# A change to a kernel

A Trainium2 kernel in raw Bass. Each change is traced through the code before it is run; then its result is given, and at the end why.

## The inputs

From the reference program:

~~~python
kernel_name = 'mk_xattn_seq_d2_seqx_r8_a2e3fc'
~~~

The reference program's inputs, by name, type and shape:

~~~text
x: float32 [4, 256, 256]
ctx_2048: float32 [4, 64, 256]
mask_Bx1xSxS2_ff0: float32 [4, 1, 256, 64]
L0_xattn_Wq: float32 [256, 256]
L0_xattn_bq: float32 [256]
L0_xattn_Wk: float32 [256, 64]
L0_xattn_bk: float32 [64]
L0_xattn_Wv: float32 [256, 64]
L0_xattn_bv: float32 [64]
L0_xattn_Wo: float32 [256, 256]
L0_xattn_bo: float32 [256]
L0_xattn_gamma: float32 [256]
L0_xattn_beta: float32 [256]
L1_xattn_ln1_scale: float32 [256]
L1_xattn_ln1_offset: float32 [256]
L1_xattn_wq1: float32 [256, 2048]
L1_xattn_bq1: float32 [2048]
L1_xattn_wk1: float32 [256, 2048]
L1_xattn_bk1: float32 [2048]
L1_xattn_wv1: float32 [256, 2048]
L1_xattn_bv1: float32 [2048]
L1_xattn_wo1: float32 [2048, 256]
L1_xattn_bo1: float32 [256]
L1_xattn_bias_k1: float32 [1, 1, 16, 128]
L1_xattn_bias_v1: float32 [1, 1, 16, 128]
L1_xattn_ln2_scale: float32 [256]
L1_xattn_ln2_offset: float32 [256]
L1_xattn_wq2: float32 [256, 2048]
L1_xattn_bq2: float32 [2048]
L1_xattn_wk2: float32 [256, 2048]
L1_xattn_bk2: float32 [2048]
L1_xattn_wv2: float32 [256, 2048]
L1_xattn_bv2: float32 [2048]
L1_xattn_wo2: float32 [2048, 256]
L1_xattn_bo2: float32 [256]
L1_xattn_bias_k2: float32 [1, 1, 16, 128]
L1_xattn_bias_v2: float32 [1, 1, 16, 128]
L1_xattn_ln_mlp_scale: float32 [256]
L1_xattn_ln_mlp_offset: float32 [256]
L1_xattn_w_fc1: float32 [256, 1024]
L1_xattn_b_fc1: float32 [1024]
L1_xattn_w_fc2: float32 [1024, 256]
L1_xattn_b_fc2: float32 [256]
~~~

## The kernel

This version passes the check below. Parts that the changes do not touch are left out, as marked.

~~~python
from contextlib import ExitStack
from functools import partial
import concourse.bass as bass
from concourse import mybir
F32, F32R = mybir.dt.float32, mybir.dt.float32r
ALU = mybir.AluOpType
ACT = mybir.ActivationFunctionType
AX_X = mybir.AxisListType.X
P = 128
B, S, S2, D = 4, 256, 64, 256
DC = D // P
TILES = B * S // P
# ... lines 13 to 20 left out
LAYERS, H, K = 2, 16, 128
HP = H // 2
KEYS = S2 + 1
CK = B * S2
SLOTS = 4
F = 1024
FC = F // P
# ... lines 28 to 31 left out
W_MAT = W_BV
# ... lines 33 to 37 left out
SPLIT_FROM = H + SLOTS
SCALE0, SCALE1 = HD ** -0.5, K ** -0.5
N_FILLS = 8
WARM_UPS = 12
def some(n):
    return not (isinstance(n, int) and n <= 0)
def kv_of(t):
    return t[:, 0:W_MAT].rearrange("p (a c) -> p a c", a=2)[:, :, 0:D]
# ... lines 46 to 51 left out
def build(nc, x_tok, xT_d, ctxT_d, mask_d, w0_d, cols0_d, rows_d, heads_d, bo_d, ln_d, fc1_d, bfc1_d, fc2_d,
          blockmask_d, ident_d, out_d):
    with ExitStack() as ctx:
# ... lines 55 to 58 left out
        def over(name, shape, where, skip=0, dtype=F32R):
            return nc.alloc_sbuf_tensor_at(name, shape, dtype, offset=place[where] + 4 * skip)
        def pb(name, shape):
            return ctx.enter_context(nc.psum_tensor(name, shape, F32))
        def sem(name):
            return ctx.enter_context(nc.semaphore(name))
# ... lines 65 to 68 left out
        X = sb("X", [P, TILES, D])
        ctxT = sb("ctxT", [P, DC, CK])
# ... lines 71 to 79 left out
        mask = sb("mask", [P, TILES, S2])
# ... lines 81 to 87 left out
        kT0 = sb("kT0", [P, DC, CK])
        kblk = sb("kblk", [P, DC, HT, S2])
        vblk = sb("vblk", [P, B, KVH, CT])
        qT0 = sb("qT0", [P, DC, S])
        scores_sb = sb("scores_sb", [P, 2, NH * S2])
# ... lines 93 to 101 left out
        ring = [sb(f"ring{w}", [P, W_MAT]) for w in range(SLOTS)]
        hcols = sb("hcols", [P, LAYERS * H, HEAD_COLS])
        kv_cols = sb("kv_cols", [P, 2, LAYERS * H])
        bq_now = sb("bq_now", [P, SLOTS])
        kT = sb("kT", [P, SLOTS, CK])
        vT = sb("vT", [P, SLOTS, CK])
        AC = sb("AC", [P, DC + 1, B, H, S2])
        VW = sb("VW", [P, B, HP, D])
# ... lines 110 to 112 left out
        xn = [sb(f"xn{i}", [P, D]) for i in range(2)] + [over("xn2", [P, D], "oT0", 0, F32), over("xn3", [P, D], "y0", 0, F32)]
        hT = [over(f"hT{i}", [P, DC, P], "qT0", i * DC * P, F32) for i in range(2)]
        sx = sb("sx", [P, H, KEYS])
        pxm = sb("pxm", [P, 2, H * KEYS])
        vo0 = over("vo0", [P, 4, P], "pxm", H * KEYS + HP * S2, F32)
        vblk_now = over("vblk_now", [P, KVH, CT], "pxm", HP * KEYS, F32)
        px = pxm[:, 0, :].rearrange("p (h t) -> p h t", t=KEYS)
        pm = pxm[:, 1, 0:H * S2].rearrange("p (h t) -> p h t", t=S2)
        mx = sb("mx", [P, H])
        sm = sb("sm", [P, H])
        rs = sb("rs", [P, H])
        pT = pT0[:, 0:HP, :]
        fc1 = sb("fc1", [P, DC, F])
        first_xn = xn[0:2] + [over(f"first_xn{j}", [P, D], "fc1", j * D, F32) for j in range(2)]
        bfc1 = sb("bfc1", [P, FC])
        fc2 = over("fc2", [P, FC, D], "kT0", 0, F32)
        fc1h, fc1l = over("fc1h", [P, DC, F], "scores_sb"), over("fc1l", [P, DC, F], "fc1")
# ... lines 130 to 135 stand in the diff
        GELUS = 4
        gelu = over("gelu", [P, GELUS, HALF * P], "AC", FC * HALF * P, F32)
        s_banks = pb("s_banks", [P, 4, 512])
        bank4 = pb("bank4", [P, 512])
        bank5 = pb("bank5", [P, 512])
        bank6 = pb("bank6", [P, 512])
        bank7 = pb("bank7", [P, 512])
        s0_ps = s_banks[:, 0:RT, :]
        pT0_ps = bank4[:, :]
# ... lines 145 to 161 left out
        def kT_ps(layer, w):
            return kT_bank[layer][:, w % 2 * CK:w % 2 * CK + CK]
        def vT_ps(layer, w):
            return vT_bank[layer][:, w % 2 * CK:w % 2 * CK + CK]
        def ac_ps(layer, w):
            return ac_bank[layer][w % 2].rearrange("p (c t) -> p c t", c=DC)
        def vw_ps(layer, w):
            return vw_bank[layer][w % 2].rearrange("p (b d) -> p b d", b=2)
        def bqk_ps(layer, w):
            return bqk_bank[layer][:, w % 2 * CK:w % 2 * CK + CK]
# ... lines 172 to 178 left out
        ident_in, bv_in, ln_in = (sem(n) for n in ("ident_in", "bv_in", "ln_in"))
        ctx_in, w0_in, w0v_in, x_in, xt0_in, xt_in, mask_in, const_in, rows_in, mlp_in = (
            sem(n) for n in ("ctx_in", "w0_in", "w0v_in", "x_in", "xt0_in", "xt_in", "mask_in", "const_in", "rows_in", "mlp_in"))
        out_done = sem("out_done")
        fills = sem("fills")
        wkrep_done = sem("wkrep_done")
        ln_stats, ln_mv, ln_eps, ln_rstd, ln_done = (
            sem(n) for n in ("ln_stats", "ln_mv", "ln_eps", "ln_rstd", "ln_done"))
        bqs_done, kT0_mm, kT0_out, v0_mm, v0_out, q0_mm, q0_out, kblk_done = (
            sem(n) for n in ("bqs_done", "kT0_mm", "kT0_out", "v0_mm", "v0_out", "q0_mm", "q0_out", "kblk_done"))
        s0_mm, sc0_done, mx0_done, sub0_done, exp0_done = (
            sem(n) for n in ("s0_mm", "sc0_done", "mx0_done", "sub0_done", "exp0_done"))
        vblk_now_done, vo0_out, pT0_mm, pT0_out, pv0_mm, o0_mm, rden0_done, o0_done, oT0_mm, oT0_out, wo0_mm, y0_done = (
            sem(n) for n in ("vblk_now_done", "vo0_out", "pT0_mm", "pT0_out", "pv0_mm", "o0_mm", "rden0_done", "o0_done", "oT0_mm", "oT0_out",
                             "wo0_mm", "y0_done"))
        xbo_done, z1_done, x1_done = (sem(n) for n in ("xbo_done", "z1_done", "x1_done"))
        w_in = [sem(f"w_in{w}") for w in range(SLOTS)]
        bo_in, hcols0_in, hcols1_in, hcols2_in = (sem(n) for n in ("bo_in", "hcols0_in", "hcols1_in", "hcols2_in"))
        head_of_row_done = sem("head_of_row_done")
        kv_cols_done = sem("kv_cols_done")
# ... lines 199 to 201 left out
        kT_mm, kT_out, vT_mm, vT_out, ac_mm, ac_out, bqk_mm, bqk_out = (
            sem(n) for n in ("kT_mm", "kT_out", "vT_mm", "vT_out", "ac_mm", "ac_out", "bqk_mm", "bqk_out"))
        headcols = sem("headcols")
        vw_mm, vw_even_out, vw_odd_out = (sem(n) for n in ("vw_mm", "vw_even_out", "vw_odd_out"))
        bias_added, out_bias_mm, out_bias_done, xbias_done = (
            sem(n) for n in ("bias_added", "out_bias_mm", "out_bias_done", "xbias_done"))
        hT_mm, hT_out, s_mm, sx_done, mx_done, sub_done, exp_done, sm_done, rs_done, pm_done = (
            sem(n) for n in ("hT_mm", "hT_out", "s_mm", "sx_done", "mx_done", "sub_done", "exp_done", "sm_done",
                             "rs_done", "pm_done"))
        half_mm, half_sx, half_mx, half_sub, half_exp, half_sm, half_rs, half_pm = (
            sem(n) for n in ("half_mm", "half_sx", "half_mx", "half_sub", "half_exp", "half_sm", "half_rs", "half_pm"))
        pT_mm, pT_out, o_mm, x_done = (sem(n) for n in ("pT_mm", "pT_out", "o_mm", "x_done"))
        hTm_mm, hTm_out, g_mm, g_out, y_mm, y_done = (
            sem(n) for n in ("hTm_mm", "hTm_out", "g_mm", "g_out", "y_mm", "y_done"))
# ... lines 216 to 221 stand in the diff
        def fc_quarter(q):
            if q < DC:
                return fc1l[:, q], fc1[:, q], fc1h[:, q]
            at = slice((q - DC) * FC // 2, (q - DC + 1) * FC // 2)
            return fc2l[:, at], fc2[:, at], fc2h[:, at]
        block = ctx.enter_context(nc.Block())
        ROUNDS = LAYERS * H // SLOTS
        HEADS0 = H
        @block.sync
        def _(sp):
            sp.dma_start(ctxT[:], ctxT_d).then_inc(ctx_in, 16)
            sp.dma_start(w0[:, :, 0:D + KVH * HD], w0_d[:, :, 0:D + KVH * HD]).then_inc(w0_in, 16)
            sp.dma_start(ring[0][:], heads_d[0, :, 0:W_MAT]).then_inc(w_in[0], 16)
# ... lines 235 to 238 left out
            sp.dma_start(ring[1][:], heads_d[1, :, 0:W_MAT]).then_inc(w_in[1], 16)
            for w in range(2, SLOTS):
                sp.dma_start(ring[w][:], heads_d[w, :, 0:W_MAT]).then_inc(w_in[w], 16)
# ... lines 242 to 252 left out
            with sp.Fori(1, H // SLOTS + 1) as r:
                for w in range(SLOTS):
                    sp.wait_ge(vw_mm, SLOTS * (r - 1) + w + 1)
                    sp.wait_ge(bias_added, SLOTS * (r - 1) + w + 1)
                    sp.dma_start(ring[w][:], heads_d[bass.ds(SLOTS * r + w, 1), :, 0:W_MAT].rearrange('a p c -> p (a c)'))\
                        .then_inc(w_in[w], 16)
            sp.wait_ge(hT_mm, HALF)
            sp.dma_start(fc1[:], fc1_d).then_inc(mlp_in, 16)
# ... lines 261 to 263 left out
            def keys_values(h):
                w = h % SLOTS
                if h < SPLIT_FROM + SLOTS:
                    sp.wait_ge(vT_mm, h - SLOTS + 1)
                else:
                    sp.wait_ge(w_lo, h - SLOTS - SPLIT_FROM + 1)
                sp.dma_start(kv_of(ring[w]), kv_of(heads_d[h, :, 0:W_MAT])).then_inc(kv_in[w], 16)
            def query_out(h):
                w = h % SLOTS
                sp.wait_ge(vw_mm, h - SLOTS + 1)
                sp.wait_ge(bias_added, h - SLOTS + 1)
                sp.dma_start(qo_of(ring[w]), qo_of(heads_d[h, :, 0:W_MAT])).then_inc(w_in[w], 16)
# ... lines 276 to 286 left out
        def _(pool):
# ... lines 288 to 292 left out
            pool.memset(sx[:, :, S2:KEYS], 0.0).then_inc(fills, 1)
            pool.wait_ge(fills, 6)
            pool.memset(vblk[0:S2, :, :, 2 * HD:2 * HD + 1], 1.0).then_inc(fills, 1)
            pool.wait_ge(fills, 7)
            pool.memset(vblk[S2:P, :, :, 2 * HD + 1:2 * HD + 2], 1.0).then_inc(fills, 1)
            pool.wait_ge(fills, N_FILLS)
            def key_blocks(b):
                pool.wait_ge(s0_mm, 2 * b)
                for c in range(DC):
                    pool.tensor_tensor(
                        kblk[:, c], kT0[:, c, bass.ds(b * S2, S2)].unsqueeze(1).to_broadcast([P, HT, S2]),
                        head_of_row[:, :].unsqueeze(2).to_broadcast([P, HT, S2]), ALU.mult).then_inc(kblk_done, 1)
            def values_of(b):
                if some(b):
# ... lines 307 to 323 left out
            def x_plus_bo(i):
                at = X[:, bass.ds(i, 1), :].rearrange("p a d -> p (a d)")
                pool.tensor_tensor(at, at, rows[:, 0:D], ALU.add).then_inc(xbo_done, 1)
# ... lines 327 to 359 left out
            def x_plus_bias(n, layer):
                pool.wait_ge(ln_done, ln_of1(n) + 1)
                at = X[:, bass.ds(n - layer * TILES, 1), :].rearrange("p a d -> p (a d)")
                pool.tensor_tensor(at, at, bo_rows[:, layer, :], ALU.add).then_inc(xbias_done, 1)
            def columns_of(first, n, layer):
                at = slice(first, first + n)
                diagonal = first * (HEAD_COLS + 1) - layer * H
                bias_v = hcols_flat[:, diagonal:diagonal + (n - 1) * (HEAD_COLS + 1) + 1:HEAD_COLS + 1]
                def column(j):
                    return hcols[:, at, j:j + 1].rearrange("p h c -> p (h c)")
                pool.tensor_tensor(kv_cols[:, C_K, at], column(C_BK), column(C_BIAS_K), ALU.subtract)                    .then_inc(kv_cols_done, 1)
                pool.tensor_tensor(kv_cols[:, C_V, at], column(C_BV), bias_v, ALU.subtract).then_inc(kv_cols_done, 1)
# ... lines 372 to 398 left out
            with pool.Fori(SLOTS + 1, LAYERS * SLOTS) as r:
# ... lines 400 to 409 left out
            def hTm_low(i):
                pool.wait_ge(hTm_hi, i + 1)
                at = slice(i * P, (i + 1) * P)
                pool.tensor_tensor(hTml[:, :, at], hTm[i % 2], hTmh[:, :, at].bitcast(F32), ALU.subtract)\
# ... lines 414 to 427 left out
        def _(act):
# ... lines 429 to 435 left out
            for c in range(DC):
                act.wait_ge(kT0_mm, c + 1)
                nc.scalar.activation(kT0[:, c], s_banks[:, c, 0:CK], ACT.Identity,
                                     bias=cols0[:, DC + c:DC + c + 1]).then_inc(kT0_out, 1)
            def q_out(b):
                if some(b):
# ... lines 442 to 446 left out
            def exp0(i, p, c):
                act.wait_ge(sub0_done, DC * i + c + 1)
                x = sc0[p][:, c * RT * HT * S2:(c + 1) * RT * HT * S2]
                nc.scalar.activation(x, x, ACT.Exp).then_inc(exp0_done, 1)
            def pT0_copy(i, g):
                act.wait_ge(pT0_mm, 4 * i + g + 1)
                if g == 0 and some(i):
                    act.wait_ge(pv0_mm, i)
                nc.scalar.copy(pT0[:, 4 * g:4 * g + 4], pT0_ps.rearrange("p (j t) -> p j t", j=4))\
                    .then_inc(pT0_out, 1)
            def vo0_copy(i):
                act.wait_ge(pv0_mm, i + 1)
                nc.scalar.copy(vo0[:], vo0_ps.rearrange("p (j t) -> p j t", j=4)).then_inc(vo0_out, 1)
            def oT0_copy(i, ps=oT0_ps):
                act.wait_ge(oT0_mm, i + 1)
                nc.scalar.copy(oT0[:], ps.rearrange("p (c t) -> p c t", c=DC)).then_inc(oT0_out, 1)
            def kT_copies(h, w, layer=0):
                act.wait_ge(kT_mm, h + 2)
                for j in range(2):
                    nc.scalar.activation(kT[:, w + j], kT_ps(layer, w + j), ACT.Identity,
                                         bias=kv_cols[:, C_K, bass.ds(h + j, 1)]).then_inc(kT_out, 1)
            def vT_copies(h, w, layer=0):
                act.wait_ge(vT_mm, h + 2)
                for j in range(2):
                    nc.scalar.activation(vT[:, w + j], vT_ps(layer, w + j), ACT.Identity,
                                         bias=kv_cols[:, C_V, bass.ds(h + j, 1)]).then_inc(vT_out, 1)
            def ac_copy(h, hh, w, layer=0):
                act.wait_ge(ac_mm, h + 1)
                nc.scalar.copy(AC[:, 0:DC, :, hh, :].rearrange("p c b a t -> p c b (a t)"),
                               ac_ps(layer, w).rearrange("p c (b t) -> p c b t", b=B)).then_inc(ac_out, 1)
            def bqk_copy(k, hh, layer=0):
                act.wait_ge(bqk_mm, k + 1)
                nc.scalar.copy(AC[:, DC, :, hh, :], bqk_bank[layer].rearrange("p (h b t) -> p b h t", h=2, b=B))\
# ... lines 480 to 482 left out
                nc.scalar.activation(px[:, 0:HP], px[:, 0:HP], ACT.Exp, scale=SCALE1).then_inc(half_exp, 1)
            def vw_odd(h, hp, w, layer=0):
                act.wait_ge(vw_mm, h + 1)
                rows_to = slice(S2 * (w % 2), S2 * (w % 2) + S2)
                nc.scalar.copy(VW[rows_to, 1::2, hp, :].rearrange("p b a d -> p b (a d)"), vw_ps(layer, w)[S2:P])\
                    .then_inc(vw_odd_out, 1)
            def hT_out_of(ps, n, p, layer):
                at = 4 * layer
                for c in range(DC):
# ... lines 492 to 497 stand in the diff
                h1, h2 = SLOTS * b + w1, SLOTS * b + w2
                hp = bass.ds(i, 1)
                next_tile = not (last and p == 1)
                kT_copies(h1, w1)
                pT0_copy(i, 0)
                vT_copies(h1, w1)
                oT0_copy(i - 1)
# ... lines 505 to 510 stand in the diff
                    for n in range(2):
# ... lines 512 to 524 stand in the diff
                    q_out(b + 1)
                vo0_copy(i)
                bqk_copy(i, bass.ds(h1, 2))
                if next_tile:
                    exp0(i + 1, 1 - p, 0)
                else:
                    vw_odd(h1, hp, w1, 2)
                    vw_odd(h2, hp, w2, 2)
            act.wait_ge(bqs_done, 1)
            for c in range(DC):
# ... lines 535 to 538 left out
            kT_copies(0, 0, 2)
            exp0(0, 0, 0)
            vT_copies(0, 0, 2)
            ac_copy(0, bass.ds(0, 1), 0)
            pT0_copy(0, 0)
            vw_odd(0, bass.ds(0, 1), 0)
            pT0_copy(0, 1)
            exp0(0, 0, 1)
            pT0_copy(0, 2)
# ... lines 548 to 553 stand in the diff
            exp0(1, 1, 0)
            act.wait_ge(kv_cols_done, 4)
            tile0(0, 1)
            with act.Fori(1, B - 1) as b:
                tile0(b, 0)
                tile0(b, 1)
            tile0(B - 1, 0, last=True)
            tile0(B - 1, 1, last=True)
            def hT_copies(n, p, layer):
# ... lines 563 to 568 left out
            def pT_copy(n, g):
                act.wait_ge(pT_mm, 2 * n + g + 1)
                if g == 0 and some(n):
                    act.wait_ge(o_mm, n)
                nc.scalar.copy(pT[:, 4 * g:4 * g + 4], pT_ps[g][:, :].rearrange("p (j t) -> p j t", j=4))\
                    .then_inc(pT_out, 1)
            def hTm_copies(i):
                act.wait_ge(hTm_mm, i + 2)
                at = 4 * LAYERS
                for t in range(i, i + 2):
                    if t >= 2:
                        act.wait_ge(hTm_lo, t - 1)
                    for c in range(DC):
                        nc.scalar.activation(hTm[t % 2][:, c], hTm_ps[t][:, c * P:(c + 1) * P],
                                             ACT.Identity, bias=ln_all[:, at + DC + c:at + DC + c + 1],
                                             scale=ln_all[:, at + c:at + c + 1]).then_inc(hTm_out, 1)
                    act.wait_ge(hTm_out, DC * (t + 1))
                    nc.scalar.copy(hTmh[:, :, t * P:(t + 1) * P], hTm[t % 2]).then_inc(hTm_hi, 1)
            def fc_high(q):
                act.wait_ge(mlp_in, 48)
                low, w, high = fc_quarter(q)
                nc.scalar.copy(high, w).then_inc(fc_hi, 1)
# ... lines 591 to 621 left out
            def pair1(k, at, w, last=False, high=None):
                h, hp = 2 * k, bass.ds(at, 1)
                after = (w + 2) % SLOTS
                ac_copy(h, bass.ds(2 * at, 1), w, 1)
                if not last:
                    vw_odd(h, hp, w, 1)
                    kT_copies(h + 2, after, 1)
                if high:
                    high(h + SLOTS, w)
                ac_copy(h + 1, bass.ds(2 * at + 1, 1), w + 1, 1)
                if not last:
                    vw_odd(h + 1, hp, w + 1, 1)
                    vT_copies(h + 2, after, 1)
                if high:
                    high(h + SLOTS + 1, w + 1)
                bqk_copy(k, bass.ds(2 * at, 2), 1)
                if last:
                    for j in range(2):
                        vw_odd(h + j, hp, w + j, 1)
            def high(h, w):
                act.wait_ge(kv_in[w], 4 * (h - w) - 4 * SPLIT_FROM + 16)
                act.wait_ge(vT_mm, h - SLOTS + 1)
                nc.scalar.copy(wh[:, w // 2, w % 2], kv_of(ring[w])).then_inc(w_hi, 1)
            vT_copies(H, 0, 1)
            act.wait_ge(o_mm, TILES)
            nc.scalar.copy(ctxTh[:], ctxT[:]).then_inc(ctx_hi, 1)
            fc_high(3)
            with act.Fori(SLOTS, LAYERS * SLOTS - 1) as r:
# ... lines 650 to 666 left out
        def _(dve):
# ... lines 668 to 677 left out
            for c in range(DC):
                dve.wait_ge(kT0_out, c + 1)
                nc.vector.tensor_tensor(
                    kblk[:, c], kT0[:, c, 0:S2].unsqueeze(1).to_broadcast([P, HT, S2]),
                    head_of_row[:, :].unsqueeze(2).to_broadcast([P, HT, S2]), ALU.mult).then_inc(kblk_done, 1)
            def tile_of(i):
                return X[:, bass.ds(i, 1), :].rearrange("p a d -> p (a d)")
            def ln_moments(x, n):
                if some(n):
# ... lines 687 to 691 left out
            def ln_normal(out, x, n):
                dve.wait_ge(ln_rstd, n + 1)
                nc.vector.tensor_scalar(out, x, mv[:, 0:1], rstd[:], ALU.subtract, ALU.mult).then_inc(ln_done, 1)
# ... lines 695 to 706 left out
            def batch_normal(k):
                first, n = BATCHES[k]
                dve.wait_ge(m_rstd, k + 1)
                for j in range(n):
# ... lines 711 to 714 left out
                    nc.vector.tensor_scalar((first_xn if k == 0 else xn)[j][:], tile_of(first + j), mv4[:, j, 0:1], rstd4[:, j:j + 1],
                                            ALU.subtract, ALU.mult).then_inc(m_done, 1)
            dve.wait_ge(mask_in, 16)
            def half0(p, c):
                return sc0[p][:, c * RT * HT * S2:(c + 1) * RT * HT * S2].rearrange("p (h t) -> p h t", t=S2)
            def max_of0(c):
                return mx0[:, c * RT * HT:(c + 1) * RT * HT]
            def masked0(i, p, c):
# ... lines 723 to 725 left out
                nc.vector.tensor_tensor(
                    half0(p, c).rearrange("p (r g) t -> p r g t", r=RT),
                    s0_ps[:, :, c * HT * S2:(c + 1) * HT * S2].rearrange("p r (g t) -> p r g t", t=S2),
                    mask[:, bass.ds(i, 1), :].unsqueeze(1).to_broadcast([P, RT, HT, S2]), ALU.add)\
                    .then_inc(sc0_done, 1)
            def max0(i, p, c):
                dve.wait_ge(sc0_done, DC * i + c + 1)
                nc.vector.tensor_reduce(max_of0(c), half0(p, c), AX_X, ALU.max).then_inc(mx0_done, 1)
            def sub0(i, p, c):
                dve.wait_ge(mx0_done, DC * i + c + 1)
                nc.vector.tensor_tensor(half0(p, c), half0(p, c), max_of0(c).unsqueeze(2)
                                        .to_broadcast([P, RT * HT, S2]), ALU.subtract).then_inc(sub0_done, 1)
# ... lines 738 to 748 left out
            def residual0(i, ps=wo0_ps):
                dve.wait_ge(wo0_mm, i + 1)
                if some(i):
# ... lines 752 to 757 left out
            def normal0(i):
                if some(i):
                    dve.wait_ge(z1_done, i)
                ln_normal(z0[:], y0[:], i)
            def bias_v_add(h, w, layer):
                dve.wait_ge(w_in[w], (h - w) * 4 + 16)
                column = bias_v_at(h, layer)
                if isinstance(h, int) and h % H == 0:
                    if layer:
                        dve.wait_ge(out_bias_mm, layer)
                    nc.vector.tensor_scalar(bias_acc[:], ring[w][:, W_O:], column, None, ALU.mult)                        .then_inc(bias_added, 1)
                else:
                    dve.wait_ge(bias_added, h)
                    nc.vector.scalar_tensor_tensor(bias_acc[:], ring[w][:, W_O:], column, bias_acc[:],
# ... lines 772 to 777 left out
            def vw_even(h, hp, w, layer=0):
                dve.wait_ge(vw_mm, h + 1)
                rows_to = slice(S2 * (w % 2), S2 * (w % 2) + S2)
                nc.vector.tensor_copy(VW[rows_to, 0::2, hp, :].rearrange("p b a d -> p b (a d)"),
                                      vw_ps(layer, w)[0:S2]).then_inc(vw_even_out, 1)
            def divide(h, done):
                nc.vector.tensor_tensor(pm[:, h, :], px[:, h, 0:S2], rs[:, h].unsqueeze(2)
                                        .to_broadcast([P, HP, S2]), ALU.mult).then_inc(done, 1)
            def add_bqk(h, layer, half, done):
                nc.vector.tensor_tensor(sx[:, h, 0:S2], first_sx_ps[layer][half].rearrange("p (j t) -> p j t", t=S2),
# ... lines 788 to 790 left out
            def subtract(h, done):
                nc.vector.tensor_tensor(px[:, h, :], sx[:, h, :], mx[:, h].unsqueeze(2).to_broadcast([P, HP, KEYS]),
                                        ALU.subtract).then_inc(done, 1)
            def total(h, done):
                nc.vector.tensor_reduce(sm[:, h], px[:, h, :], AX_X, ALU.add).then_inc(done, 1)
            def first_half(layer):
                h0 = slice(0, HP)
# ... lines 798 to 802 left out
                dve.wait_ge(half_mx, layer + 1)
                subtract(h0, half_sub)
            def first_half_weights(layer):
                h0 = slice(0, HP)
                dve.wait_ge(half_exp, layer + 1)
                total(h0, half_sm)
                dve.wait_ge(half_sm, layer + 1)
                nc.vector.reciprocal(rs[:, h0], sm[:, h0]).then_inc(half_rs, 1)
                if layer:
# ... lines 812 to 817 stand in the diff
                h1, h2 = SLOTS * b + w1, SLOTS * b + w2
                hp = bass.ds(i, 1)
                next_tile = not (last and p == 1)
                max0(i, p, 1)
                out0(i - 1, 1 - p)
                sub0(i, p, 1)
                if next_tile:
                    bias_v_add(h1, w1, 0)
# ... lines 826 to 842 stand in the diff
                    normal0(i - 1)
                    first_half(0)
                    bias_v_add(h1, w1, 0)
                    bias_v_add(h2, w2, 0)
                    first_half_weights(0)
            dve.wait_ge(fills, N_FILLS)
            v_ps = v0_ps.rearrange("p (b k d) -> p b k d", b=B, k=KVH)
            bv = rows[:, 4 * D:].rearrange("p (k d) -> p k d", k=KVH).unsqueeze(1).to_broadcast([P, B, KVH, HD])
            for c in range(DC):
# ... lines 852 to 855 left out
            vw_even(0, bass.ds(0, 1), 0)
            dve.wait_ge(bv_in, 16)
            dve.wait_ge(v0_mm, 1)
            for half in range(2):
                part = slice(S2 * half, S2 * half + S2)
                nc.vector.tensor_tensor(vblk[part, :, :, HD * half:HD * half + HD], v_ps[part], bv[part], ALU.add)\
                    .then_inc(v0_out, 1)
            for c in range(DC):
                masked0(1, 1, c)
                bias_v_add(c, c, 0)
# ... lines 866 to 871 stand in the diff
                tile0(b, 0)
                tile0(b, 1)
            tile0(B - 1, 0, last=True)
            tile0(B - 1, 1, last=True)
            def scores_out(n, b):
                dve.wait_ge(s_mm, n + 1)
                nc.vector.tensor_tensor(
                    sx[:, :, 0:S2], sx_ps.rearrange("p r (j t) -> p (r j) t", t=S2),
                    AC[:, DC, bass.ds(b, 1)].rearrange("p a h t -> p (a h) t"), ALU.add).then_inc(sx_done, 1)
# ... lines 881 to 883 left out
                nc.vector.tensor_tensor(px[:], sx[:], mx[:].unsqueeze(2).to_broadcast([P, H, KEYS]), ALU.subtract)\
# ... lines 885 to 890 left out
            def weights(n):
                dve.wait_ge(rs_done, n + 1)
                if some(n):
                    dve.wait_ge(pT_mm, 2 * n)
                nc.vector.tensor_tensor(pm[:], px[:, :, 0:S2], rs[:].unsqueeze(2).to_broadcast([P, H, S2]),
                                        ALU.mult).then_inc(pm_done, 1)
            def first_tile(layer):
                n = layer * TILES
                h1 = slice(HP, H)
                w = SLOTS - 2
# ... lines 901 to 903 left out
                add_bqk(h1, layer, 1, sx_done)
                dve.wait_ge(sx_done, n + 1)
                maximum(h1, mx_done)
                dve.wait_ge(mx_done, n + 1)
                subtract(h1, sub_done)
                for j in range(2):
                    vw_even(heads + j, bass.ds(HP - 1, 1), w + j, 1 if layer else 2)
# ... lines 911 to 913 left out
                total(h1, sm_done)
                dve.wait_ge(sm_done, n + 1)
                nc.vector.reciprocal(rs[:, h1], sm[:, h1]).then_inc(rs_done, 1)
                dve.wait_ge(rs_done, n + 1)
                divide(h1, pm_done)
# ... lines 919 to 922 left out
            def attention(layer):
                n0 = layer * TILES
                heads = layer * H + H
                def pair(b, first=False, last=False):
                    for p in range(2):
# ... lines 928 to 949 left out
                        if last and p == 1 and not mlp:
                            dve.wait_ge(rs_done, n + 1)
                            dve.wait_ge(pT_mm, 2 * n)
                            divide(slice(0, HP), half_pm)
                            divide(slice(HP, H), pm_done)
# ... lines 955 to 969 left out
            def low(h, w):
                dve.wait_ge(w_hi, h - SPLIT_FROM + 1)
                nc.vector.tensor_tensor(wl[:, w // 2, w % 2], kv_of(ring[w]), wh[:, w // 2, w % 2].bitcast(F32),
                                        ALU.subtract).then_inc(w_lo, 1)
            def pair1(k, at, w, split=True):
                h, hp = 2 * k, bass.ds(at, 1)
                for j in range(2):
                    bias_v_add(h + j, w + j, 1)
                    vw_even(h + j, hp, w + j, 1)
                    if split:
                        low(h + SLOTS + j, w + j)
            dve.wait_ge(hcols2_in, 16)
            dve.wait_ge(ctx_hi, 1)
            nc.vector.tensor_tensor(ctxTl[:], ctxT[:], ctxTh[:].bitcast(F32), ALU.subtract).then_inc(ctx_lo, 1)
            def fc_low(q):
                dve.wait_ge(fc_hi, q + 1)
                low, w, high = fc_quarter(q)
                nc.vector.tensor_tensor(low, w, high.bitcast(F32), ALU.subtract).then_inc(fc_lo, 1)
# ... lines 988 to 1001 left out
            with dve.Fori(SLOTS + 1, LAYERS * SLOTS - 1) as r:
# ... lines 1003 to 1006 left out
            for j in range(2):
                bias_v_add(LAYERS * H - 2 + j, SLOTS - 2 + j, 1)
            first_half_weights(1)
            attention(1)
            def gelu_parts(k):
# ... lines 1012 to 1017 left out
                nc.vector.tensor_tensor(gTl[:, f], gelu[:, k % GELUS], gTh[:, f].bitcast(F32), ALU.subtract)\
# ... lines 1019 to 1039 left out
        def _(pe):
            def mm(out, lhsT, rhs, k=0, n=1, **kw):
                return nc.tensor.matmul(out, lhsT, rhs, start=(k == 0), stop=(k == n - 1), **kw)
            def mm3(out, lhsT, rhs, k=0, n=1, **kw):
                (ah, al), (bh, bl) = lhsT, rhs
                nc.tensor.matmul(out, ah, bh, start=(k == 0), stop=False, **kw)
                nc.tensor.matmul(out, al, bh, start=False, stop=False, **kw)
                return nc.tensor.matmul(out, ah, bl, start=False, stop=(k == n - 1), **kw)
# ... lines 1048 to 1053 left out
            for m in range(DC):
                for c in range(DC):
                    last = mm(s_banks[:, m, 0:CK], wk_rep[:, c, m * P:(m + 1) * P], ctxT[:, c], c, DC)
                last.then_inc(kT0_mm, 1)
            def q0(b, i=None):
# ... lines 1059 to 1062 left out
                else:
                    pe.wait_ge(xt_in, 16)
                    if some(i):
                        pe.wait_ge(y0_done, i)
                for m in range(DC):
                    for c in range(DC):
                        last = mm(ps[m], w0[:, c, m * P:(m + 1) * P], xT[:, c, bass.ds(b * S, S)], c, DC,
                                  skip_group_check=True)
                    last.then_inc(q0_mm, 1)
            q0(0)
            def s0(i, p):
# ... lines 1074 to 1076 left out
                if some(i):
                    pe.wait_ge(sc0_done, DC * i)
                    pe.wait_ge(kT_out, 2 * i)
                    pe.wait_ge(vT_out, 2 * i)
                else:
                    pe.wait_ge(kT0_out, DC)
                for c in range(DC):
                    for t in range(RT):
                        rows_of = slice(t * ROWS, (t + 1) * ROWS)
                        last = mm(s0_ps[:, t, c * HT * S2:(c + 1) * HT * S2], qT0[rows_of, c, p * P:(p + 1) * P],
                                  kblk[rows_of, c].rearrange("p g t -> p (g t)"), skip_group_check=True)
                last.then_inc(s0_mm, 1)
            def turn0(i, p, g):
                if g % 2 == 0:
                    pe.wait_ge(exp0_done, DC * i + g // 2 + 1)
                if some(4 * i + g):
                    pe.wait_ge(pT0_out, 4 * i + g)
                if g == 0 and some(i):
# ... lines 1095 to 1099 left out
            def values0(i, b):
                pe.wait_ge(pT0_out, 4 * i + 4)
                pe.wait_ge(vblk_now_done, b + 1)
                for hp in range(NH // 2):
                    j, at = hp % 4, hp // 4
                    last = mm(vo0_ps[j * CT:(j + 1) * CT, at * P:(at + 1) * P], vblk_now[:, hp * 2 // G, :], pT0[:, hp],
                              skip_group_check=True)
                last.then_inc(pv0_mm, 1)
            def turn_back0(i):
                pe.wait_ge(vo0_out, i + 1)
                if some(i):
# ... lines 1111 to 1119 left out
            def wo0(i, ps=wo0_ps):
                pe.wait_ge(oT0_out, i + 1)
                for c in range(DC):
                    last = mm(ps, oT0[:, c], w0[:, c, D + 2 * KVH * HD:], c, DC, skip_group_check=True)
                last.then_inc(wo0_mm, 1)
            def keys(h, w, layer=0):
                pe.wait_ge(w_in[w], (h - w) * 4 + 16)
                if some(h):
                    pe.wait_ge(kT_out, h - w % 2)
                if layer == 0:
                    pe.wait_ge(sc0_done, h - w % 2 + DC)
                for c in range(DC):
                    last = mm(kT_ps(layer, w), ring[w][:, W_K + c * K:W_K + (c + 1) * K], ctxT[:, c], c, DC,
                              skip_group_check=True)
                last.then_inc(kT_mm, 1)
            def vals(h, w, layer=0):
                if some(h):
                    pe.wait_ge(vT_out, h - w % 2)
                for c in range(DC):
# ... lines 1139 to 1144 stand in the diff
                for c in range(DC):
                    at = slice(c * K, (c + 1) * K)
                    last = mm3(kT_ps(1, w), (wh[:, w // 2, w % 2, 0, at], wl[:, w // 2, w % 2, 0, at]),
                               (ctxTh[:, c], ctxTl[:, c]), c, DC, skip_group_check=True)
                last.then_inc(kT_mm, 1)
            def vals3(h, w):
                pe.wait_ge(vT_out, h - w % 2)
                for c in range(DC):
                    at = slice(c * K, (c + 1) * K)
                    last = mm3(vT_ps(1, w), (wh[:, w // 2, w % 2, 1, at], wl[:, w // 2, w % 2, 1, at]),
                               (ctxTh[:, c], ctxTl[:, c]), c, DC, skip_group_check=True)
                last.then_inc(vT_mm, 1)
            def ac(h, w, layer=0):
                pe.wait_ge(kT_out, h + 1)
                if layer == 1:
                    pe.wait_ge(w_in[w], (h - w) * 4 + 16)
                if layer == 1:
                    pe.wait_ge(ac_out, h - 1)
                elif some(h):
                    pe.wait_ge(ac_out, h)
                for j in range(DC):
                    last = mm(ac_ps(layer, w)[:, j], ring[w][:, W_QT + j * P:W_QT + (j + 1) * P], kT[:, w],
                              skip_group_check=True)
                last.then_inc(ac_mm, 1)
            def bqk(k, h, w, layer=0):
                pe.wait_ge(headcols, k + 1)
                if some(k):
# ... lines 1172 to 1174 left out
                for j in range(2):
                    last = mm(bqk_ps(layer, w + j), bq_now[:, w + j:w + j + 1].to_broadcast([P, P]), kT[:, w + j], skip_group_check=True)
                last.then_inc(bqk_mm, 1)
            def vw(h, w, layer=0):
                pe.wait_ge(vT_out, h + 1)
                if layer == 1:
                    pe.wait_ge(vw_even_out, h - 1)
# ... lines 1182 to 1184 left out
                elif some(h):
                    pe.wait_ge(vw_even_out, h)
                    pe.wait_ge(vw_odd_out, h)
                for pair_of in range(2):
                    at = slice(pair_of * P, (pair_of + 1) * P)
                    last = mm(vw_ps(layer, w)[:, pair_of], vT[:, w, at], ring[w][:, W_O:], skip_group_check=True)
                last.then_inc(vw_mm, 1)
# ... lines 1192 to 1200 left out
            def first_scores(layer, half):
# ... lines 1202 to 1204 left out
                if layer == 0:
                    pe.wait_ge(sc0_done, DC * TILES)
                elif half == 0:
                    pe.wait_ge(x_done, n)
                else:
                    pe.wait_ge(vT_out, LAYERS * H)
                for c in range(DC):
                    last = mm(first_sx_ps[layer][half], hT[0][:, c],
                              AC[:, c, 0, half * HP:(half + 1) * HP, :].rearrange("p h t -> p (h t)"), c, DC)
                last.then_inc(s_mm if half else half_mm, 1)
            def tile0(b, p, last=False):
                i = 2 * b + p
# ... lines 1217 to 1230 stand in the diff
                ac(h1, w1)
                if next_tile:
                    s0(i + 1, 1 - p)
                    wo0(i - 1)
                else:
                    wo0(i - 1)
                    pe.wait_ge(vT_out, H)
                    for n in range(2):
                        hT_turn(first_hT_ps[n], n, n)
                turn0(i, p, 2)
                if next_tile:
                    vw(h1, w1)
                ac(h2, w2)
                if not next_tile:
                    first_scores(0, 0)
                turn0(i, p, 3)
                if next_tile:
                    vw(h2, w2)
# ... lines 1249 to 1251 left out
                if not next_tile:
                    pe.wait_ge(hT_out, 2 * DC)
                bqk(i, h1, w1)
            def context_values():
                wv = slice(D + KVH * HD, D + 2 * KVH * HD)
                pe.wait_ge(w0v_in, 16)
                for b in range(B):
                    for half in range(2):
                        for c in range(DC):
                            last = mm(v0_ps[S2 * half:S2 * half + S2, b * KVH * HD:(b + 1) * KVH * HD],
                                      ctxT[:, c, b * S2:(b + 1) * S2], w0[:, c, wv], c, DC)
                last.then_inc(v0_mm, 1)
            s0(0, 0)
            keys(0, 0, 2)
            keys(1, 1, 2)
            vals(0, 0, 2)
            vals(1, 1, 2)
            ac(0, 0)
            pe.wait_ge(ident_in, 16)
            pe.wait_ge(kT_out, 2)
            turn0(0, 0, 0)
            context_values()
            pe.wait_ge(vT_out, 2)
            vw(0, 0)
            turn0(0, 0, 1)
            s0(1, 1)
            turn0(0, 0, 2)
            ac(1, 1)
            turn0(0, 0, 3)
            vw(1, 1)
            pe.wait_ge(v0_out, 2)
# ... lines 1283 to 1288 stand in the diff
                tile0(b, 1)
            tile0(B - 1, 0, last=True)
            tile0(B - 1, 1, last=True)
            def hT_turn_ahead(n, p):
                pe.wait_ge(hT_out, DC * n)
                hT_turn(hT_ps, n, p)
            def scores(n, p, b):
                pe.wait_ge(hT_out, DC * n + DC)
                if some(n):
                    pe.wait_ge(sx_done, n)
# ... lines 1299 to 1304 left out
            def half_turn(n, g):
                if some(n):
                    pe.wait_ge(pT_out, 2 * n)
                for j in range(4):
                    hp = 4 * g + j
                    last = nc.tensor.transpose(pT_ps[g][:, j * P:(j + 1) * P],
                                               pm[:, 2 * hp:2 * hp + 2, :].rearrange("p h t -> p (h t)"), ident[:])
# ... lines 1312 to 1328 left out
            def values(n, b, halfway=None):
                if some(n):
                    pe.wait_ge(x_done, n)
                for hp in range(HP):
                    if halfway and hp == HP // 2:
                        halfway()
                    if hp % 4 == 0:
                        pe.wait_ge(pT_out, 2 * n + hp // 4 + 1)
                    last = mm(o_ps, pT[:, hp], VW[:, bass.ds(b, 1), hp, :].rearrange("p a d -> p (a d)"), hp, HP)
# ... lines 1338 to 1349 left out
            def fc1_product(half, f):
# ... lines 1351 to 1355 left out
                for c in range(DC):
                    w, t = slice(f * P, (f + 1) * P), slice(half * HALF * P, (half + 1) * HALF * P)
                    last = mm3(g_ps[f % 2], (fc1h[:, c, w], fc1l[:, c, w]), (hTmh[:, c, t], hTml[:, c, t]), c, DC)
                last.then_inc(g_mm, 1)
            def attention(layer):
                n0 = layer * TILES
                heads = layer * H + H
                def pair(b, first=False, last=False):
                    n = n0 + 2 * b
                    mlp = last and layer + 1 == LAYERS
                    for p in range(2):
                        if p == 0:
# ... lines 1368 to 1372 left out
                            if first:
                                if layer == 0:
                                    turn_o0(TILES - 1, 1, last_oT0_ps)
                                pe.wait_ge(vw_even_out, heads)
# ... lines 1377 to 1379 left out
                        elif not mlp:
                            for w in range(2):
                                vals(heads + w, w, layer + 1)
# ... lines 1383 to 1394 left out
                        if last and p == 0 and not mlp:
                            for w in range(2):
                                keys(heads + w, w, layer + 1)
# ... lines 1398 to 1408 left out
                for j in range(2):
                    vw(heads - 2 + j, SLOTS - 2 + j, 1 if layer else 2)
# ... lines 1411 to 1418 left out
            def pair1(k, w, ahead=False, last=False, split=True):
                h, after = 2 * k, (w + 2) % SLOTS
                keys_of, vals_of = (keys3, vals3) if split else (partial(keys, layer=1), partial(vals, layer=1))
# ... lines 1422 to 1442 left out
            with pe.Fori(SLOTS, LAYERS * SLOTS - 2) as r:
# ... lines 1444 to 1449 left out
            for half in range(TILES // HALF):
# ... lines 1451 to 1456 left out
                for j, f in order:
# ... lines 1458 to 1462 left out
                    t = slice(j * P, (j + 1) * P)
                    last = mm3(y_ps[i % len(y_ps)], (gTh[:, f, t], gTl[:, f, t]), (fc2h[:, f], fc2l[:, f]), f, FC)
                    if f == FC - 1:
                        last.then_inc(y_mm, 1)
def kernel(**inputs):
# ... lines 1468 to 1479 left out
    for i in range(LAYERS):
        def get(name):
            return a[f"{p1}{name}{i + 1}"]
        for at, name in ((W_K, "wk"), (W_V, "wv")):
            heads[i, :, :, at:at + D] = get(name).reshape(DC, P, H, K).transpose(2, 1, 0, 3).reshape(H, P, D)
        heads[i, :, :, W_QT:W_QT + D] = get("wq").reshape(D, H, K).transpose(1, 2, 0)
        heads[i, :, :, W_O:W_O + D] = get("wo").reshape(H, K, D)
        for h in range(H):
            heads[i, h, :, W_BV + h] = get("bias_v").reshape(H, K)[h]
        for j, name in enumerate(("bk", "bq", "bias_k", "bv")):
            heads[i, :, :, W_COL + j] = get(name).reshape(H, K)
# ... lines 1491 to 1493 left out
    arrays = {
        "x_tok": x.reshape(TILES, P, D).transpose(1, 0, 2),
        "xT": rows_by_chunk(x.reshape(-1, D).T),
        "ctxT": rows_by_chunk(c.reshape(-1, D).T),
        "mask": a["mask_Bx1xSxS2_ff0"].reshape(TILES, P, S2).transpose(1, 0, 2),
# ... lines 1499 to 1505 left out
        "fc1": rows_by_chunk(a[p1 + "w_fc1"]),
# ... lines 1507 to 1522 left out
~~~

## The check

Each version is built for the chip and then run in the instruction-level simulator with its race detector on. The run must end, and the outputs must be finite and agree with the reference within bounds. A version can fail by a data race, a semaphore race, a deadlock, NaN or inf, wrong values, a read of memory that it has not written, or a refusal by the build. The simulator fills memory that was never written with NaN and refuses most reads of bytes that still belong to an earlier tile.

## Change 1, to the kernel above

~~~diff
--- before.py
+++ after.py
@@ -130,6 +130,8 @@
         fc2h, fc2l = over("fc2h", [P, FC, D], "scores_sb", DC * F), over("fc2l", [P, FC, D], "kT0")
         wh, wl = (over(n, [P, SLOTS // 2, 2, 2, D], where) for n, where in (("wh", "xT"), ("wl", "mask")))
         ctxTh, ctxTl = over("ctxTh", [P, DC, CK], "z0"), over("ctxTl", [P, DC, CK], "o0_0")
+        w0h, w0l = (over(n, [P, 2, 2, D], "fc1", i * F) for i, n in enumerate(("w0h", "w0l")))
+        ctx0h, ctx0l = (over(n, [P, DC, CK], "pxm", i * H * KEYS) for i, n in enumerate(("ctx0h", "ctx0l")))
         hTm = [z[:].rearrange("p (c t) -> p c t", c=DC) for z in (z0, z1)]
         hTmh, hTml = over("hTmh", [P, DC, B * S], "xT"), over("hTml", [P, DC, B * S], "mask")
         gTh, gTl = over("gTh", [P, FC, HALF * P], "ring0"), over("gTl", [P, FC, HALF * P], "AC")
@@ -216,6 +218,7 @@
         xb2_done = sem("xb2_done")
         kv_in = [sem(f"kv_in{w}") for w in range(SLOTS)]
         ctx_hi, ctx_lo, w_hi, w_lo = (sem(n) for n in ("ctx_hi", "ctx_lo", "w_hi", "w_lo"))
+        ctx0_hi, ctx0_lo, w0_hi, w0_lo = (sem(n) for n in ("ctx0_hi", "ctx0_lo", "w0_hi", "w0_lo"))
         fc_hi, fc_lo, hTm_hi, hTm_lo, g_hi, g_lo = (
             sem(n) for n in ("fc_hi", "fc_lo", "hTm_hi", "hTm_lo", "g_hi", "g_lo"))
         m_stats, m_mv, m_eps, m_rstd, m_done = (sem(n) for n in ("m_stats", "m_mv", "m_eps", "m_rstd", "m_done"))
@@ -492,6 +495,16 @@
                     nc.scalar.activation(hT[p][:, c], ps[:, c * P:(c + 1) * P], ACT.Identity,
                                          bias=ln_all[:, at + DC + c:at + DC + c + 1],
                                          scale=ln_all[:, at + c:at + c + 1]).then_inc(hT_out, 1)
+            def vw_even0(h, hp, w):
+                act.wait_ge(vw_mm, h + 1)
+                rows_to = slice(S2 * (w % 2), S2 * (w % 2) + S2)
+                nc.scalar.copy(VW[rows_to, 0::2, hp, :].rearrange("p b a d -> p b (a d)"), vw_ps(0, w)[0:S2])\
+                    .then_inc(vw_even_out, 1)
+            def high0(h, w):
+                act.wait_ge(w_in[w], (h - w) * 4 + 16)
+                if some(h - 2):
+                    act.wait_ge(vT_mm, h - w % 2)
+                nc.scalar.copy(w0h[:, w % 2], kv_of(ring[w])).then_inc(w0_hi, 1)
             def tile0(b, p, last=False):
                 i = 2 * b + p
                 w1, w2 = 2 * p, 2 * p + 1
@@ -505,6 +518,8 @@
                 pT0_copy(i, 1)
                 exp0(i, p, 1)
                 ac_copy(h1, bass.ds(h1, 1), w1)
+                if next_tile:
+                    high0(h1 + 2, (w1 + 2) % SLOTS)
                 if not next_tile:
                     act.wait_ge(ln_in, 16)
                     act.wait_ge(hT_mm, 2)
@@ -512,13 +527,16 @@
                         hT_out_of(first_hT_ps[n], n, n, 0)
                 pT0_copy(i, 2)
                 if next_tile:
+                    high0(h2 + 2, (w2 + 2) % SLOTS)
                     vw_odd(h1, hp, w1)
+                    vw_even0(h1, hp, w1)
                 else:
                     ac_copy(h2, bass.ds(h2, 1), w2)
                 pT0_copy(i, 3)
                 if next_tile:
                     ac_copy(h2, bass.ds(h2, 1), w2)
                     vw_odd(h2, hp, w2)
+                    vw_even0(h2, hp, w2)
                 else:
                     first_exp(0)
                 if p == 0 and not last:
@@ -548,6 +566,9 @@
             ac_copy(1, bass.ds(1, 1), 1)
             pT0_copy(0, 3)
             vw_odd(1, bass.ds(0, 1), 1)
+            nc.scalar.copy(ctx0h[:], ctxT[:]).then_inc(ctx0_hi, 1)
+            for w in range(2, SLOTS):
+                high0(w, w)
             q_out(1)
             vo0_copy(0)
             bqk_copy(0, bass.ds(0, 2))
@@ -812,6 +833,10 @@
                     dve.wait_ge(pT_mm, 2 * layer * TILES)
                 dve.wait_ge(half_rs, layer + 1)
                 divide(h0, half_pm)
+            def low0(h, w):
+                dve.wait_ge(w0_hi, h - 1)
+                nc.vector.tensor_tensor(w0l[:, w % 2], kv_of(ring[w]), w0h[:, w % 2].bitcast(F32), ALU.subtract)\
+                    .then_inc(w0_lo, 1)
             def tile0(b, p, last=False):
                 i = 2 * b + p
                 w1, w2 = 2 * p, 2 * p + 1
@@ -826,17 +851,18 @@
                     bias_v_add(h2, w2, 0)
                     masked0(i + 1, 1 - p, 0)
                     residual0(i - 1)
-                    vw_even(h1, hp, w1)
+                    low0(h1 + 2, (w1 + 2) % SLOTS)
                     masked0(i + 1, 1 - p, 1)
                     moments0(i - 1)
                     max0(i + 1, 1 - p, 0)
                     normal0(i - 1)
+                    low0(h2 + 2, (w2 + 2) % SLOTS)
                     sub0(i + 1, 1 - p, 0)
-                    vw_even(h2, hp, w2)
                     if last:
                         dve.wait_ge(x1_done, HALF)
                         batch_moments(0)
                 else:
+                    dve.wait_ge(vT_mm, H)
                     batch_normal(0)
                     residual0(i - 1)
                     moments0(i - 1)
@@ -866,6 +892,10 @@
             max0(1, 1, 0)
             sub0(1, 1, 0)
             vw_even(1, bass.ds(0, 1), 1)
+            dve.wait_ge(ctx0_hi, 1)
+            nc.vector.tensor_tensor(ctx0l[:], ctxT[:], ctx0h[:].bitcast(F32), ALU.subtract).then_inc(ctx0_lo, 1)
+            for w in range(2, SLOTS):
+                low0(w, w)
             tile0(0, 1)
             dve.wait_ge(hcols1_in, 16)
             with dve.Fori(1, B - 1) as b:
@@ -1139,6 +1169,22 @@
                     last = mm(vT_ps(layer, w), ring[w][:, W_V + c * K:W_V + (c + 1) * K], ctxT[:, c], c, DC,
                               skip_group_check=True)
                 last.then_inc(vT_mm, 1)
+            def keys0(h, w):
+                pe.wait_ge(w0_lo, h - 1)
+                pe.wait_ge(kT_out, h - w % 2)
+                pe.wait_ge(sc0_done, h - w % 2 + DC)
+                for c in range(DC):
+                    at = slice(c * K, (c + 1) * K)
+                    last = mm3(kT_ps(0, w), (w0h[:, w % 2, 0, at], w0l[:, w % 2, 0, at]), (ctx0h[:, c], ctx0l[:, c]), c, DC,
+                               skip_group_check=True)
+                last.then_inc(kT_mm, 1)
+            def vals0(h, w):
+                pe.wait_ge(vT_out, h - w % 2)
+                for c in range(DC):
+                    at = slice(c * K, (c + 1) * K)
+                    last = mm3(vT_ps(0, w), (w0h[:, w % 2, 1, at], w0l[:, w % 2, 1, at]), (ctx0h[:, c], ctx0l[:, c]), c, DC,
+                               skip_group_check=True)
+                last.then_inc(vT_mm, 1)
             def keys3(h, w):
                 pe.wait_ge(w_lo, h - SPLIT_FROM + 1)
                 pe.wait_ge(kT_out, h - w % 2)
@@ -1217,14 +1263,14 @@
                 w1, w2 = 2 * p, 2 * p + 1
                 h1, h2 = SLOTS * b + w1, SLOTS * b + w2
                 next_tile = not (last and p == 1)
-                keys(h1, w1)
-                keys(h2, w2)
+                keys0(h1, w1)
+                keys0(h2, w2)
                 if p:
                     pe.wait_ge(q0_out, DC * (b + 1 if last else b + 2))
                 turn_back0(i - 1)
                 turn0(i, p, 0)
-                vals(h1, w1)
-                vals(h2, w2)
+                vals0(h1, w1)
+                vals0(h2, w2)
                 turn_o0(i - 1, 1 - p)
                 turn0(i, p, 1)
                 pe.wait_ge(bqk_out, i)
@@ -1283,6 +1329,7 @@
             q0(1, 0)
             values0(0, 0)
             bqk(0, 0, 0)
+            pe.wait_ge(ctx0_lo, 1)
             tile0(0, 1)
             with pe.Fori(1, B - 1) as b:
                 tile0(b, 0)
~~~

### Trace

1. Hunks in order.
 - Overlays: `w0h`, `w0l` at `fc1` elements 0 and 1024; `ctx0h`, `ctx0l` at `pxm` elements 0 and 1040.
 - Semaphores `ctx0_hi`, `ctx0_lo`, `w0_hi`, `w0_lo`.
 - ScalarE: `vw_even0`, `high0`, called in `tile0` when `next_tile`; prologue copy of `ctxT` and `high0` for heads 2, 3.
 - VectorE: `low0` replaces `vw_even` in `tile0`; the last tile gains `wait_ge(vT_mm, H)`; prologue writes `ctx0l` and runs `low0` for heads 2, 3.
 - TensorE: `keys0`, `vals0` with three products each; a wait on `ctx0_lo` before `tile0(0, 1)`.

2. Extents. `w0h` is 2*2*256 = 1024 elements, so the pair covers 0..2047, exactly `fc1` (2*1024). `ctx0h` is 2*256 = 512 elements, 0..511, and `vblk_now` starts at 8*65 = 520. `ctx0l` is 1040..1551, and `vo0` starts at 1040+512 = 1552. The neighbours do not overlap. From 520, `vblk_now` has 520 elements before `ctx0l`. Its CT is bounded by four blocks on 128 partitions, so 32; the KVH line is left out. No SBUF is added.

3. Who else writes those bytes in layer 0? `first_xn` lies at `fc1` 0..511 and is written by `batch_normal(0)`. `first_half(0)` writes `px` 0..519, over `ctx0h`; `divide` writes `pm` from 1040, over `ctx0l`. All three follow the new `dve.wait_ge(vT_mm, H)`. `vT_mm` is incremented once per head, so 16 means head 15's values finished, and TensorE matmuls complete in program order, so every key product finished too. `first_exp` follows `half_sub`. The DMA into `fc1` waits for `hT_mm` HALF, later still. This closes the end of life.

4. First writes. `ctx0h` is copied after `vw_odd(1)` on ScalarE, which has waited for `kT0_mm`, a product of `ctxT`. `ctx0l` waits for `ctx0_hi`, and TensorE waits for `ctx0_lo`. Tile (0,1) is the first to use either. `w0h` for head 2 waits `w_in[2]` >= 16; head 3 waits `w_in[3]` >= 16 and `vT_mm` >= 2, met by the prologue values. Overlays declared in left-out lines cannot be traced.

5. Counts. `high0(h)` makes `w0_hi` h-1 (head 2 gives 1), `low0(h)` waits for h-1 and makes `w0_lo` h-1, and `keys0(h)` waits for h-1. A middle tile, b=1, p=0: h1=4, h2=5, and it prepares heads 6 and 7 in slots 2 and 3. The waits are `w_in` >= (6-2)*4+16 = 32, the second load. Tile (3,0) prepares 14 and 15; tile (3,1) prepares none. The final count is 14 and `keys0(15)` waits for 14.

6. Is a half of `w0h` reused early? `high0(6)` rewrites `w0h[:, 0]`, last used by head 4, and waits `vT_mm` >= 6. `high0(7)` waits `vT_mm` >= 7-1 = 6, covering heads 4 and 5. Those matmuls waited for `low0` of their heads, so VectorE's read of the old `w0h` and the old `w0l` are finished as well.

7. Removed `w_in` wait. `keys` waited for the ring load, and `ac` and `vw` in layer 0 relied on it. Now `w_in` is awaited on ScalarE, then `w0_hi`, `w0_lo`, `keys0` carry the order to TensorE. Could the refill overwrite `ring[w]` while `low0` reads it? It waits `vw_mm` for that head, and `vw` needs `vT_out`, which needs `vals0`, which follows `w0_lo`. Ordered.

8. `vw_even_out` has increments from two engines. VectorE gives heads 0, 1, ScalarE gives 2..13 (six tiles), and VectorE 14, 15 in `first_tile`: 16 in all, meeting `wait_ge(vw_even_out, heads)`. Up to head 14 `vw(h)` waits for h before producing `vw_mm` h+1, and each copy needs that `vw_mm`, so those increments are in a chain; heads 14 and 15 are both copied by VectorE. No wait can be met by the wrong one.

9. Deadlock, tile i. VectorE's `low0(h1+2)` needs `high0` after `ac_copy(h1)`. That needs `ac`, `exp0(i, p, 1)` and `oT0_copy(i-1)`, fed by `sub0` and `out0`, both earlier on VectorE. `low0(h2+2)` needs `pT0_copy(i, 2)`, fed by `turn0(i, p, 2)` after `s0(i+1)`, whose `sc0_done` DC*(i+1) is already met. The DMA for head 4 in tile (0,1) needs `vw_mm` 1 and `bias_added` 1, both from the prologue. In tile (3,1) `vals0(15)` needs `turn_back0` and `turn0`, `w0_lo` 14 and `sc0_done` 16, all from the previous tile or earlier VectorE work. No cycle shows.

10. Order lost with the moved `vw_even`. Formerly `vw(h2)` waiting `vw_even_out` >= h2 also implied `residual0(i-1)`. Did `values0(i)` need that, if `vo0_ps` shares a bank with `wo0_ps`? The bank assignments are left out. But `q0` has its own `y0_done` wait, and in tile (3,1) no `vw` stands before the last values, while VectorE still runs `residual0(6)` there. So the old edge did not exist in that tile, which speaks against a dependence. The printed lines show no fault, only an unproved spot.

11. The other direction: PSUM reuse of the vw bank. `vw` waits for both even and odd outputs. `turn_back0` waits for `vo0_out`, and `vo0_copy(i)` follows `vw_even0(h2)` on ScalarE, so that edge is stronger than before. `masked0` is protected by `s0(i+1)`, queued after the older transposes.

12. Operands. `kv_of(ring[w])` is [P, 2, 256] and matches `w0h[:, w % 2]`. Float32r outputs from ScalarE and VectorE mirror `wh`, `wl`. `vw_even0` reads partitions 0..63 of PSUM on ScalarE, which has PSUM access per the Trainium skill's "PSUM — Partial Sum Buffer", and writes matching or shifted rows as `vw_odd` does. In `mm3`, `start` only at c=0 opens each group; the Trainium skill says it clears bits, not data, so head w's finished half of the bank survives the next group. The three products sum to a value close to fp32.

13. Weighing. No certain fault appears. The riskiest new access is `first_xn` and `px` over the split operands, closed by `dve.wait_ge(vT_mm, H)`. The remaining doubt is the implicit order of step 10 and unseen overlays. The forecast is that it passes.

Verdict before the run: it passes the check (chance of passing: 77 in 100).

### Result

The version passed the check. It also gave the right result on a Trainium2 chip.

## Why change 1 passed

A near version failed with a data race:

~~~text
RaceCondition: Single-core race (core 0)
WRITE(first_xn1_56) without proper synchronization with prior op READ(w0h_66) which is PE instruction #629, but this WRITE is only synchronized with PE instructions through #622.
Prior Instruction I-3426 :  PE Matmult out=[dt.float32@s_banks_set+1536:[[2048, 128], [1, 256]]] in=[dt.float32r@ctx0l_69_set:[[512, 128], [1, 256]], dt.float32r@w0h_66_set+256:[[1024, 128], [1, 128]]] start_tensor_calc=False stop_tensor_calc=False tile_size=(128, 128) tile_position=(0, 0) 
[cut]
~~~

From that version to this one:

~~~diff
--- before.py
+++ after.py
@@ -496,4 +496,9 @@
                                          bias=ln_all[:, at + DC + c:at + DC + c + 1],
                                          scale=ln_all[:, at + c:at + c + 1]).then_inc(hT_out, 1)
+            def vw_even0(h, hp, w):
+                act.wait_ge(vw_mm, h + 1)
+                rows_to = slice(S2 * (w % 2), S2 * (w % 2) + S2)
+                nc.scalar.copy(VW[rows_to, 0::2, hp, :].rearrange("p b a d -> p b (a d)"), vw_ps(0, w)[0:S2])\
+                    .then_inc(vw_even_out, 1)
             def high0(h, w):
                 act.wait_ge(w_in[w], (h - w) * 4 + 16)
@@ -525,4 +530,5 @@
                     high0(h2 + 2, (w2 + 2) % SLOTS)
                     vw_odd(h1, hp, w1)
+                    vw_even0(h1, hp, w1)
                 else:
                     ac_copy(h2, bass.ds(h2, 1), w2)
@@ -531,4 +537,5 @@
                     ac_copy(h2, bass.ds(h2, 1), w2)
                     vw_odd(h2, hp, w2)
+                    vw_even0(h2, hp, w2)
                 else:
                     first_exp(0)
@@ -845,5 +852,4 @@
                     masked0(i + 1, 1 - p, 0)
                     residual0(i - 1)
-                    vw_even(h1, hp, w1)
                     low0(h1 + 2, (w1 + 2) % SLOTS)
                     masked0(i + 1, 1 - p, 1)
@@ -853,9 +859,9 @@
                     low0(h2 + 2, (w2 + 2) % SLOTS)
                     sub0(i + 1, 1 - p, 0)
-                    vw_even(h2, hp, w2)
                     if last:
                         dve.wait_ge(x1_done, HALF)
                         batch_moments(0)
                 else:
+                    dve.wait_ge(vT_mm, H)
                     batch_normal(0)
                     residual0(i - 1)
~~~

The easiest place to break was the end of life of the split operands. `first_xn` overlays `fc1` from element 0 and `w0h` overlays the same start. `first_xn1` covers elements 256 to 511, which is `w0h[:, 0, 1]`, the value weights of an even head. In the last tile that is head 14.

On the last tile's path the near version had no wait between `sub0(i, p, 1)` and `batch_normal(0)`. The diff also moves `vw_even` to ScalarE, which adds no VectorE wait on TensorE, so the new wait is the line that removes this race. Its message names WRITE(`first_xn1_56`) against the PE read of `w0h_66+256` by instruction #629, with the write ordered only after PE #622. The read takes 128 elements and is paired with `ctx0l`, so it is the third product of `mm3` in `vals0`, and likely head 14's.

This version adds `dve.wait_ge(vT_mm, H)`. `vals0` is the last user of each head's operands and increments `vT_mm` once per head, so 16 means head 15 is done. The Trainium skill states in "TensorE: Matmul & The Clock Gate" that matmuls start and complete in program order, so all earlier products are done too. The same wait stands before `first_half(0)` and `first_half_weights(0)`, whose writes cover `ctx0h` and `ctx0l`. A race there without the wait is not run.

The deciding rule, that a write over an overlay must be ordered after the last reader, here by a wait, comes from the code and the message.

The trace in hindsight. The forecast was right. Step 3 decided it: it placed `first_xn` on elements 0 to 511 of `fc1`, put `px` and `pm` over `ctx0h` and `ctx0l`, and closed all three with the new wait. Step 13 named that same access as the riskiest, and the near version failed exactly there. 

Some parts rest on left-out lines: `first_exp` after `half_sub` in step 3, the `KVH` extent in step 2, `vw`'s branch for head 15 in step 8, and the bank assignments in steps 10 and 11. The pass in the simulator with its race detector settles the doubt of step 10 and the unseen overlays for that checker. The chip run gave a right result, which does not by itself prove the order.

To carry over. When new operands are overlaid on a buffer that another engine later uses under another name, find the first write under each other name and check that it waits for the last read of the new operands, here a count that only the final matmul group reaches.
